# Order of logit matmuls, logit evacuation and second-layernorm refinement within the pair pipeline, with a separate order for the draining steps

A Trainium2 kernel in raw Bass, reviewed for correctness before it was run.

## The reference

~~~python
import numpy as np
import jax
import jax.numpy as jnp
def _softmax(x, axis=-1):
    return jax.nn.softmax(x, axis=axis)
def _gelu(x):
    return jax.nn.gelu(x, approximate=True)
def _silu(x):
    return jax.nn.silu(x)
def _sigmoid(x):
    return jax.nn.sigmoid(x)
def _layernorm(x, axis=-1, eps=1e-05):
    m = jnp.mean(x, axis=axis, keepdims=True)
    v = jnp.var(x, axis=axis, keepdims=True)
    return (x - m) / jnp.sqrt(v + eps)
def _scatter_add(tgt, idx, src, axis=0):
    return tgt.at[idx].add(src)
def _segment_sum(src, seg, n):
    return jax.ops.segment_sum(src, seg, n)
kernel_name = 'mk_flamingo_gated_d1_seqx_r8_5a0d71'
def setup_inputs(seed: int=0):
    np.random.seed(seed)
    _w = jnp.asarray
    def _rec_inputs():
        import jax
        import jax.numpy as jnp
        _rk = jax.random.key(seed)
        x = 7.22e-05 + 1 * jax.random.normal(jax.random.fold_in(_rk, 1), (32, 64, 512), jnp.float32)
        _lenS = 64 - jax.random.randint(jax.random.fold_in(_rk, 7), (32,), 0, max(1, 64 // 4) + 1, jnp.int32)
        _lenS2 = 64 - jax.random.randint(jax.random.fold_in(_rk, 8), (32,), 0, max(1, 64 // 4) + 1, jnp.int32)
        _ctx_4096P = jax.random.normal(jax.random.fold_in(_rk, 11), (32, 16, 512), jnp.float32)
        _ctx_4096c = jax.random.dirichlet(jax.random.fold_in(_rk, 511), 0.3 * jnp.ones((16,), jnp.float32), (32, 64))
        _ctx_4096t = jnp.einsum('bsk,bkd->bsd', _ctx_4096c, _ctx_4096P)
        _ctx_4096t = _ctx_4096t * jax.lax.rsqrt(jnp.mean(jnp.square(_ctx_4096t)) + 1e-12) * 0.953939
        ctx_4096 = 4.13588e-05 + 0.999923 * (_ctx_4096t + 0.3 * jax.random.normal(jax.random.fold_in(_rk, 611), (32, 64, 512), jnp.float32))
        _g = jax.random.normal(jax.random.fold_in(_rk, 9001), (2, 1), jnp.float32)
        _g = jnp.sign(_g) * jnp.maximum(jnp.abs(_g), 1.0) + (_g == 0) * 1.0
        g_xattn = _g[0]
        g_ffn = _g[1]
        return (x, ctx_4096, g_xattn, g_ffn)
    x, ctx_4096, g_xattn, g_ffn = _rec_inputs()
    def _L0_xattn_setup():
        import jax, jax.numpy as jnp
        import numpy as np
        HEADS = 8
        WINDOW = 16
        def _pointwise(W, b, t):
            return jnp.einsum('oc,bct->bot', W, t) + b[None, :, None]
        key = jax.random.key(seed)
        ks = jax.random.split(key, 10)
        B, C, T = (4, 64, 512)
        s = 0.02
        return {'x': jax.random.normal(ks[0], (B, C, T), jnp.float32), 'cond': jax.random.normal(ks[1], (B, C, T), jnp.float32), 'Wq': jax.random.normal(ks[2], (C, C), jnp.float32) * s, 'bq': jnp.zeros((C,), jnp.float32), 'Wk': jax.random.normal(ks[3], (C, C), jnp.float32) * s, 'bk': jnp.zeros((C,), jnp.float32), 'Wv': jax.random.normal(ks[4], (C, C), jnp.float32) * s, 'bv': jnp.zeros((C,), jnp.float32), 'Wo': jax.random.normal(ks[5], (C, C), jnp.float32) * s, 'bo': jnp.zeros((C,), jnp.float32)}
    _L0_xattn_all = _L0_xattn_setup()
    _L0_xattn_in = {k: v for k, v in _L0_xattn_all.items() if k in ('Wq', 'bq', 'Wk', 'bk', 'Wv', 'bv', 'Wo', 'bo')}
    del _L0_xattn_all
    def _L0_ffn_setup():
        import jax, jax.numpy as jnp
        import numpy as np
        N_STREAMS = 4
        DIM = 128
        SINKHORN_ITERS = 50
        SINKHORN_TAU = 0.1
        RMS_EPS = 1.1920929e-07
        def sinkhorn_log(logits, num_iters=SINKHORN_ITERS, tau=SINKHORN_TAU):
            Z = logits / tau
            u0 = jnp.zeros(Z.shape[:-1], Z.dtype)
            v0 = jnp.zeros_like(u0)
            def step(carry, _):
                u, v = carry
                u = -jax.nn.logsumexp(Z + v[..., None, :], axis=-1)
                v = -jax.nn.logsumexp(Z + u[..., :, None], axis=-2)
                return ((u, v), None)
            (u, v), _ = jax.lax.scan(step, (u0, v0), None, length=num_iters)
            return jnp.exp(Z + u[..., :, None] + v[..., None, :])
        key = jax.random.key(seed)
        ks = jax.random.split(key, 6)
        B, T = (4, 256)
        n, C = (N_STREAMS, DIM)
        wd = n * C
        x = jax.random.normal(ks[0], (B, T, wd), dtype=jnp.float32)
        W_res = 0.01 * jax.random.normal(ks[1], (n * n, wd), dtype=jnp.float32)
        W_pre = 0.01 * jax.random.normal(ks[2], (n, wd), dtype=jnp.float32)
        W_post = 0.01 * jax.random.normal(ks[3], (n, wd), dtype=jnp.float32)
        H_res_base = jnp.full((n, n), -0.5, dtype=jnp.float32)
        H_res_base = H_res_base.at[jnp.arange(n), jnp.arange(n)].set(0.0)
        H_pre_base = jnp.zeros((n,), dtype=jnp.float32).at[0].set(1.0)
        H_post_base = jnp.zeros((n,), dtype=jnp.float32)
        gate = jnp.array([5.0], dtype=jnp.float32)
        W_branch = 1.0 / np.sqrt(C) * jax.random.normal(ks[4], (C, C), dtype=jnp.float32)
        return {'x': x, 'W_res': W_res, 'W_pre': W_pre, 'W_post': W_post, 'H_res_base': H_res_base, 'H_pre_base': H_pre_base, 'H_post_base': H_post_base, 'gate': gate, 'W_branch': W_branch}
    _L0_ffn_all = _L0_ffn_setup()
    _L0_ffn_in = {k: v for k, v in _L0_ffn_all.items() if k in ('W_res', 'W_pre', 'W_post', 'H_res_base', 'H_pre_base', 'H_post_base', 'gate', 'W_branch')}
    del _L0_ffn_all
    return {'x': x, 'ctx_4096': ctx_4096, 'g_xattn': g_xattn, 'g_ffn': g_ffn, 'L0_xattn_Wq': _L0_xattn_in['Wq'], 'L0_xattn_bq': _L0_xattn_in['bq'], 'L0_xattn_Wk': _L0_xattn_in['Wk'], 'L0_xattn_bk': _L0_xattn_in['bk'], 'L0_xattn_Wv': _L0_xattn_in['Wv'], 'L0_xattn_bv': _L0_xattn_in['bv'], 'L0_xattn_Wo': _L0_xattn_in['Wo'], 'L0_xattn_bo': _L0_xattn_in['bo'], 'L0_ffn_W_res': _L0_ffn_in['W_res'], 'L0_ffn_W_pre': _L0_ffn_in['W_pre'], 'L0_ffn_W_post': _L0_ffn_in['W_post'], 'L0_ffn_H_res_base': _L0_ffn_in['H_res_base'], 'L0_ffn_H_pre_base': _L0_ffn_in['H_pre_base'], 'L0_ffn_H_post_base': _L0_ffn_in['H_post_base'], 'L0_ffn_gate': _L0_ffn_in['gate'], 'L0_ffn_W_branch': _L0_ffn_in['W_branch']}
def reference(x, ctx_4096, g_xattn, g_ffn, L0_xattn_Wq, L0_xattn_bq, L0_xattn_Wk, L0_xattn_bk, L0_xattn_Wv, L0_xattn_bv, L0_xattn_Wo, L0_xattn_bo, L0_ffn_W_res, L0_ffn_W_pre, L0_ffn_W_post, L0_ffn_H_res_base, L0_ffn_H_pre_base, L0_ffn_H_post_base, L0_ffn_gate, L0_ffn_W_branch):
    import jax
    import jax.numpy as jnp
    def _L0_xattn_ref(x, cond, Wq, bq, Wk, bk, Wv, bv, Wo, bo):
        import jax, jax.numpy as jnp
        import numpy as np
        HEADS = 8
        WINDOW = 16
        def _pointwise(W, b, t):
            return jnp.einsum('oc,bct->bot', W, t) + b[None, :, None]
        B, C, T = x.shape
        H, W = (HEADS, WINDOW)
        hd = C // H
        scale = hd ** (-0.5)
        pad_left = W // 2
        pad_right = W - pad_left - 1
        q = _pointwise(Wq, bq, x)
        k = _pointwise(Wk, bk, cond)
        v = _pointwise(Wv, bv, cond)
        k = jnp.pad(k, ((0, 0), (0, 0), (pad_left, pad_right)))
        v = jnp.pad(v, ((0, 0), (0, 0), (pad_left, pad_right)))
        idx = jnp.arange(T)[:, None] + jnp.arange(W)[None, :]
        k_win = k[:, :, idx].reshape(B, H, hd, T, W)
        v_win = v[:, :, idx].reshape(B, H, hd, T, W)
        qh = q.reshape(B, H, hd, T)
        dots = jnp.einsum('bhdt,bhdtw->bhtw', qh, k_win) * scale
        attn = jax.nn.softmax(dots, axis=-1)
        out = jnp.einsum('bhtw,bhdtw->bhdt', attn, v_win)
        out = out.reshape(B, C, T)
        return _pointwise(Wo, bo, out)
    def _L0_ffn_ref(x, W_res, W_pre, W_post, H_res_base, H_pre_base, H_post_base, gate, W_branch):
        import jax, jax.numpy as jnp
        import numpy as np
        N_STREAMS = 4
        DIM = 128
        SINKHORN_ITERS = 50
        SINKHORN_TAU = 0.1
        RMS_EPS = 1.1920929e-07
        def sinkhorn_log(logits, num_iters=SINKHORN_ITERS, tau=SINKHORN_TAU):
            Z = logits / tau
            u0 = jnp.zeros(Z.shape[:-1], Z.dtype)
            v0 = jnp.zeros_like(u0)
            def step(carry, _):
                u, v = carry
                u = -jax.nn.logsumexp(Z + v[..., None, :], axis=-1)
                v = -jax.nn.logsumexp(Z + u[..., :, None], axis=-2)
                return ((u, v), None)
            (u, v), _ = jax.lax.scan(step, (u0, v0), None, length=num_iters)
            return jnp.exp(Z + u[..., :, None] + v[..., None, :])
        B, T, nC = x.shape
        n = N_STREAMS
        C = nC // n
        x_norm = x * jax.lax.rsqrt(jnp.mean(x * x, axis=-1, keepdims=True) + RMS_EPS)
        H_res_logits = (x_norm @ W_res.T).reshape(B, T, n, n) + H_res_base
        H_pre_logits = x_norm @ W_pre.T + H_pre_base
        H_post_logits = x_norm @ W_post.T + H_post_base
        H_res = sinkhorn_log(H_res_logits)
        H_pre = jax.nn.softmax(H_pre_logits, axis=-1)
        H_post = jax.nn.softmax(H_post_logits, axis=-1)
        g = jax.nn.sigmoid(gate)[0]
        I = jnp.eye(n, dtype=H_res.dtype)
        H_res = (1.0 - g) * I + g * H_res
        x_streams = x.reshape(B, T, n, C)
        x_pre = jnp.einsum('btnc,btn->btc', x_streams, H_pre)
        y = x_pre @ W_branch
        x_mixed = jnp.einsum('btij,btjc->btic', H_res, x_streams)
        y_distributed = jnp.einsum('btc,btn->btnc', y, H_post)
        return (x_mixed + y_distributed).reshape(B, T, nC)
    x = x + jnp.tanh(g_xattn[0]) * _L0_xattn_ref(_layernorm(x, axis=-1), ctx_4096, L0_xattn_Wq, L0_xattn_bq, L0_xattn_Wk, L0_xattn_bk, L0_xattn_Wv, L0_xattn_bv, L0_xattn_Wo, L0_xattn_bo)
    x = x + jnp.tanh(g_ffn[0]) * _L0_ffn_ref(_layernorm(x, axis=-1), L0_ffn_W_res, L0_ffn_W_pre, L0_ffn_W_post, L0_ffn_H_res_base, L0_ffn_H_pre_base, L0_ffn_H_post_base, L0_ffn_gate, L0_ffn_W_branch)
    return x
_drawn_inputs = setup_inputs
def setup_inputs(seed=0):
    import zlib
    import numpy as np
    out = dict(_drawn_inputs(seed))
    spreads = {'L0_xattn_bq': (0.0, 0.8),
     'L0_xattn_bk': (0.0, 2.0),
     'L0_xattn_bv': (0.0, 0.642),
     'L0_xattn_bo': (0.0, 0.1),
     'L0_ffn_H_post_base': (0.0, 0.335)}
    factors = {'ctx_4096': 8.0, 'L0_xattn_Wq': 8.0, 'L0_xattn_Wk': 8.0, 'L0_xattn_Wv': 8.0}
    for name, (base, spread) in spreads.items():
        noise = np.random.default_rng([zlib.crc32(name.encode()), seed]).standard_normal(out[name].shape)
        drawn = base * np.exp(spread * noise) if base else spread * noise
        out[name] = jnp.asarray(drawn.astype(out[name].dtype))
    for name, factor in factors.items():
        out[name] = (out[name] * factor).astype(out[name].dtype)
    return out
~~~

## The kernel before

This version passed the check below.

Parts that the change does not touch are left out, as marked.

~~~python
from contextlib import ExitStack
import numpy as np
import concourse.bass as bass
from concourse import mybir
F32 = mybir.dt.float32
BF16 = mybir.dt.bfloat16
ALU = mybir.AluOpType
ACT = mybir.ActivationFunctionType
AX = mybir.AxisListType
P = 128
B, C, T = 32, 64, 512
HEADS, WINDOW = 8, 16
HD = C // HEADS
SCALE = float(HD) ** -0.5
PAD = WINDOW // 2
U, V = 4, 4
TB = 32
NTB = T // TB
KW = 48
NBLK = NTB + 1
TP = NBLK * TB
VW = TB + 1
PAIRS = B // 2
GT = 4
NG = NTB // GT
GROUPS = PAIRS * NG
NS, DIM = 4, 128
NTOK = B * C
TILES = NTOK * NS // P
QT = P // TB
NLOG = NS * NS + 2 * NS
NG1 = NS + 1
ITERS = 50
TAU = 0.1
LN_EPS = 1e-5
RMS_EPS = 1.1920929e-07
NEG = -1e30
LIFT = 2.0 ** 100
LN_LIFT = 100 * float(np.log(2.0))
C_BQ, C_BK, C_BV, C_BO, C_GX, C_GF, C_GATE, C_BASE = 0, 1, 2, 3, 4, 5, 6, 7
NSMALL = C_BASE + NLOG
K_ID, K_MASK, K_TOK, K_HEAD = 0, P, P + KW, 2 * P + KW
NCONST = K_HEAD + V
NPICK = NS * P + 2 * (NS - 1)
HALVES = 2 * (ITERS - 1)
STREAMS = 3
UNROLL = 7
assert (ITERS - 1) % UNROLL == 0
class Step:
    def __init__(self, i, c, per=2):
        self.i, self.c, self.per, self.fixed = i, c, per, isinstance(i, int)
    def at(self, off):
        return Step(self.i, self.c + off, self.per)
    def exists(self):
        return not self.fixed or 0 <= self.p < PAIRS
    @property
    def p(self):
# ... lines 58 to 61 left out
    @property
    def uses(self):
        return self.i * (self.per // 2) + (self.c // 2 + 1)
class Group:
    def __init__(self, step, g):
        self.step, self.g = step.at(g // NG), g % NG
    def at(self, off):
        return Group(self.step, self.g + off)
    def exists(self):
        return self.step.exists()
    @property
    def n(self):
        return self.step.i * (2 * NG) + (self.step.c * NG + self.g)
    @property
    def b(self):
        return self.g % 2
def build(nc, x, ctxin, small, consts, pick_rows, w4, wl, wb, out, xn_dram):
    with ExitStack() as ctx:
        def sb(name, shape, dt=F32):
            return ctx.enter_context(nc.sbuf_tensor(name, shape, dt))
        def pb(name, shape):
            return ctx.enter_context(nc.psum_tensor(name, shape, F32))
        def sem(name):
            return ctx.enter_context(nc.semaphore(name))
# ... lines 86 to 117 left out
        o_c = [sb(f"o_c{b}", [P, T]) for b in range(2)]
        x2 = [sb(f"x2_{b}", [P, T]) for b in range(2)]
        stats2 = sb("stats2", [P, 6])
        mv2 = [sb(f"mv2_{b}", [P, 2]) for b in range(2)]
        ln2 = [sb(f"ln2_{b}", [P, 4]) for b in range(2)]
        xn2 = [sb(f"xn2_{b}", [P, T]) for b in range(2)]
        mv_all = sb("mv_all", [P, PAIRS, 2])
        xr_all = sb("xr_all", [P, PAIRS, QT * DIM])
        xr_t = [sb(f"xr_t{b}", [P, QT * P]) for b in range(2)]
        z_all = sb("z_all", [P, PAIRS, QT * DIM])
        logit = sb("logit", [P, PAIRS, NLOG])
        s_ps = [pb(f"s_ps{b}", [P, 2, 512]) for b in range(2)]
        o_ps = pb("o_ps", [P, GT, 256])
        l_ps = o_ps[:, 0, U * VW:U * VW + NLOG]
        a_ps = pb("a_ps", [P, 512])
        b_ps = pb("b_ps", [P, 512])
        NZERO = 13
# ... lines 135 to 138 left out
        x_ld, c_ld, r_ld = sem2("x_ld"), sem2("c_ld"), sem2("r_ld")
        vx, xn_st = sem2("vx"), sem2("xn_st")
        st1_raw, st1, ln1_a, y1, nw1, xn_rdy = (sem(s) for s in ("st1_raw", "st1", "ln1_a", "y1", "nw1", "xn_rdy"))
        q_mm, k_mm, v_mm, q_ev, k_ev, v_ev, vt = (sem(s) for s in ("q_mm", "k_mm", "v_mm", "q_ev", "k_ev", "v_ev", "vt"))
        sc, mx, sub, ex, tr, pv, dn, rd, ov, nrm = (
            sem(s) for s in ("sc", "mx", "sub", "ex", "tr", "pv", "dn", "rd", "ov", "nrm"))
        oc, wo, xres, x2_rdy = sem("oc"), sem("wo"), sem("xres"), sem("x2_rdy")
        st2_raw, st2, mvc, ln2_a, y2, nw2, xn2_rdy = (
            sem(s) for s in ("st2_raw", "st2", "mvc", "ln2_a", "y2", "nw2", "xn2_rdy"))
        xt_mm, xt_ev, l_mm, l_ev, z_mm, z_ev = (sem(s) for s in ("xt_mm", "xt_ev", "l_mm", "l_ev", "z_mm", "z_ev"))
        def settle(eng):
            eng.sem_inc(settled, 1)
        def run_pairs(eng, program, after_first=lambda: None):
# ... lines 152 to 163 left out
            program(Step(PAIRS // 2 + 1, 0))
        def row(t, s):
            return t[:, bass.ds(s.p, 1), :].rearrange("p a n -> p (a n)")
        x_pair = x.rearrange("(q b) c t -> q (b c) t", b=2)
# ... lines 168 to 203 left out
        def flat(t):
            return t[:].rearrange("p a b -> p (a b)") if len(t.shape) == 3 else t[:].rearrange("p a b c -> p (a b c)")
        out_rows = out.rearrange("b c n -> (b c) n").rearrange("(q t r) (j n) -> q (r j) t n", t=QT, r=TB, j=NS)
        m_ps = [s_ps[0][:, 0, :], s_ps[1][:, 0, :], s_ps[0][:, 1, :], s_ps[1][:, 1, :]]
# ... lines 208 to 220 left out
        def tiles(t):
            return t.rearrange("p (t n) -> p t n", t=QT)
        def refine_and_apply(eng, s, mv, ln, step, src, dst, done):
            var, y, t = mv[:, 1:2], ln[:, 1:2], ln[:, 2:3]
            settle(eng)
# ... lines 226 to 235 left out
        def normalise_input(eng, s2):
            eng.wait_ge(y1, s2.p + 1)
            if s2.at(-2).exists():
                eng.wait_ge(q_mm, s2.p - 1)
            refine_and_apply(eng, s2, mv1[s2.b], ln1[s2.b], nw1, x_in[s2.b][:], xn[s2.b][:], xn_rdy)
        with nc.Block() as block:
            @block.sync
            def _(sp):
# ... lines 244 to 257 left out
                def pair(s):
# ... lines 259 to 270 left out
                    if m2.exists():
                        sp.wait_ge(xn2_rdy, m2.p + 1)
                        sp.dma_start(pick(xn_pair, m2), xn2[m2.b][:]).then_inc(xn_st[m2.b], 16)
                    if s1.exists():
                        sp.wait_ge(vt, s1.p + 1)
                        settle(sp)
                        last = Group(s1.at(-2), NG - 1)
                        if s1.fixed and s1.p == 0:
                            sp.wait_ge(cleared, 3)
                        if last.exists():
                            sp.wait_ge(pv, last.n + 1)
                        for u in range(U):
                            r = slice(TB * u, TB * u + TB)
                            sp.dma_start(v_bd[s1.b][r, u, :, :], v_t[s1.b][r, :, :]).then_inc(vx[s1.b], 16)
                run_pairs(sp, pair)
                for stored in xn_st:
                    sp.wait_ge(stored, 16 * PAIRS // 2)
                for k in range(4):
# ... lines 289 to 291 left out
                def store(s):
                    sp.wait_ge(out_rdy, s.p + 1)
                    settle(sp)
                    sp.dma_start(pick_tile(out_rows, s), tiles(row(z_all, s))).then_inc(out_st, 16)
                run_mix(sp, store)
                sp.wait_ge(out_st, 16 * PAIRS)
            @block.tensor
            def _(pe):
                pe.wait_ge(w_ld, 16)
                def scores(n):
                    s = n.step
                    if n.g == 0 and s.fixed and s.p == 0:
                        pe.wait_ge(const_rdy, 2)
                        pe.wait_ge(zeroed, NZERO)
                        pe.wait_ge(const_ld, 16)
                    if n.g == 0:
                        pe.wait_ge(q_ev, s.p + 1)
                        pe.wait_ge(k_ev, s.p + 1)
                    if n.at(-2).exists():
                        pe.wait_ge(sub, n.n - 1)
                    for h in range(2):
                        bank = s_ps[n.b][:, h, 0:2 * V * KW]
                        pe.matmul(bank, ident_bf[:], mask_bf[:].unsqueeze(1).broadcast_to([P, 2 * V, KW]),
                                  start=True, stop=False, skip_group_check=True)
                        for e in range(2):
                            tb = n.g * GT + 2 * h + e
                            t0 = tb * TB
                            mm = pe.matmul(s_ps[n.b][:, h, e * V * KW:(e + 1) * V * KW],
                                           q_bd[s.b][:, tb].rearrange("p u t -> p (u t)"),
                                           k_bd[s.b][:, :, t0:t0 + KW], start=False, stop=(e == 1), skip_group_check=True)
                    mm.then_inc(sc, 1)
                def values(n):
                    s = n.step
                    if n.g == 0:
                        pe.wait_ge(vx[s.b], s.uses * 16 * U)
                    pe.wait_ge(tr, n.n + 1)
                    if n.at(-1).exists():
                        pe.wait_ge(ov, n.n)
                    for e in range(GT):
                        for k in range(2):
                            mm = pe.matmul(o_ps[:, e, 0:U * VW], prob_t[n.b][:, k, e, :],
                                           v_bd[s.b][:, :, n.g * GT + e + k, :], start=(k == 0), stop=(k == 1))
                    mm.then_inc(pv, 1)
                def rows_transposed(m, s1):
                    pe.wait_ge(xn2_rdy, m.p + 1)
                    if s1.exists():
                        pe.wait_ge(v_ev, s1.p + 1)
                    else:
                        pe.wait_ge(z_ev, m.p)
                    for j in range(NS):
                        mm = pe.transpose(a_ps[:, j * P:(j + 1) * P], xn2[m.b][:, j * P:(j + 1) * P], ident)
                    mm.then_inc(xt_mm, 1)
                def logits(m):
                    if m.fixed and m.p == 0:
                        pe.wait_ge(wf_ld, 32)
                    pe.wait_ge(xt_ev, m.p + 1)
                    before = Group(m, 3 * NG - 2)
                    pe.wait_ge(ov, before.n + 1 if before.exists() else GROUPS)
                    for j in range(NS):
                        mm = pe.matmul(l_ps, xr_t[m.b][:, j:QT * P:NS], wl_sb[:, j, :],
                                       start=(j == 0), stop=(j == NS - 1))
                    mm.then_inc(l_mm, 1)
                def branch(m, s1):
                    if s1.exists():
                        pe.wait_ge(q_ev, s1.p + 1)
                    for t in range(QT):
                        mm = pe.matmul(a_ps[:, t * DIM:(t + 1) * DIM], xr_t[m.b][:, t * P:(t + 1) * P], wb_sb[:],
                                       start=True, stop=True)
                    mm.then_inc(z_mm, 1)
                def pair(s):
                    s1, m1, m2, m3 = s.at(1), s.at(-1), s.at(-2), s.at(-3)
                    for g in range(NG):
                        n = Group(s, g)
                        if n.exists():
                            scores(n)
                        if g == 1 and m3.exists():
                            logits(m3)
                        if n.at(-2).exists():
                            values(n.at(-2))
                        if g == 3 and m2.exists():
                            rows_transposed(m2, s1)
                        if g == 3 and m1.exists():
                            pe.wait_ge(oc, m1.p + 1)
                            if s1.exists():
                                pe.wait_ge(k_ev, s1.p + 1)
                            pe.matmul(b_ps[:], w4_sb[:, 3, :], o_c[m1.b][:], start=True, stop=True).then_inc(wo, 1)
                        if g == 0 and s1.exists():
                            pe.wait_ge(xn_rdy, s1.p + 1)
                            if m3.exists():
                                pe.wait_ge(xt_ev, m3.p + 1)
                            elif s.exists():
                                pe.wait_ge(v_ev, s.p + 1)
                            pe.matmul(a_ps[:], w4_sb[:, 0, :], xn[s1.b][:], start=True, stop=True).then_inc(q_mm, 1)
                        if g == 1 and s1.exists():
                            pe.wait_ge(c_ld[s1.b], s1.uses * 16)
                            if m2.exists():
                                pe.wait_ge(x2_rdy, m2.p + 1)
                            elif s.exists():
                                pe.wait_ge(k_ev, s.p + 1)
                            pe.matmul(b_ps[:], w4_sb[:, 1, :], ctx_in[s1.b][:], start=True, stop=True).then_inc(k_mm, 1)
                        if g == 1 and m3.exists():
                            branch(m3, s1)
                        if g == 2 and s1.exists():
                            if m3.exists():
                                pe.wait_ge(z_ev, m3.p + 1)
                            else:
                                pe.wait_ge(q_ev, s1.p + 1)
                            pe.matmul(a_ps[:], w4_sb[:, 2, :], ctx_in[s1.b][:], start=True, stop=True).then_inc(v_mm, 1)
                run_pairs(pe, pair)
                pe.wait_ge(sub, GROUPS)
                pe.wait_ge(z_ev, PAIRS)
                pe.wait_ge(l_ev, PAIRS)
                def to_rows(src, n, dst, done):
                    for t in range(QT):
                        for j in range(NS):
                            c0 = t * P + NS - 1 - j
                            mm = pe.matmul(dst[:, t * PAIRS * n:(t + 1) * PAIRS * n].rearrange("p (a k) -> p a k", k=n),
                                           pick_sb[:, c0:c0 + P], src[:, :, j, :], start=(j == 0), stop=(j == NS - 1))
                    mm.then_inc(done, 1)
                def branch_mixed(s):
                    pe.wait_ge(g_rdy, s.p + 1)
                    if s.at(-2).exists():
                        pe.wait_ge(gz_ev, s.p - 1)
                    for t in range(QT):
                        mm = pe.matmul(m_ps[s.b][:, t * DIM:(t + 1) * DIM], gbd[s.b][:, t].rearrange("p a i -> p (a i)"),
                                       row(z_all, s)[:, t * DIM:(t + 1) * DIM], start=True, stop=True)
                    mm.then_inc(gz_mm, 1)
                def rows_mixed(s):
                    pe.wait_ge(h_rdy[s.b], s.uses)
                    if s.at(-4).exists():
                        pe.wait_ge(out_rdy, s.p - 3)
                    for t in range(QT):
                        mm = pe.matmul(m_ps[s.c % 4][:, t * DIM:(t + 1) * DIM],
                                       h_bd[s.c % 4][:, t].rearrange("p a i -> p (a i)"),
                                       row(xr_all, s)[:, t * DIM:(t + 1) * DIM], start=True, stop=True)
                    mm.then_inc(hx_mm, 1)
                pe.wait_ge(pick_ld, 16)
# ... lines 429 to 437 left out
            def _(v):
# ... lines 439 to 448 left out
                def clear():
                    v.wait_ge(const_ld, 16)
                    v.tensor_copy(ident_bf[:], ident).then_inc(const_rdy, 1)
                    v.tensor_copy(mask_bf[:], consts_sb[:, K_MASK:K_MASK + KW]).then_inc(const_rdy, 1)
                    v.wait_ge(act_g, 3)
                    v.tensor_scalar(gains[:, 6:7], gains[:, 2:3], 1.0, None, ALU.add).then_inc(vec_g, 1)
                    v.wait_ge(vec_g, 1)
                    v.reciprocal(gains[:, 7:8], gains[:, 6:7]).then_inc(vec_g, 1)
                    v.wait_ge(vec_g, 2)
                    v.tensor_tensor(gains[:, 4:5], gains[:, 7:8], gains[:, 1:2], ALU.mult).then_inc(vec_g, 1)
                    v.wait_ge(vec_g, 3)
                    v.tensor_tensor(gains[:, 5:6], gains[:, 1:2], gains[:, 4:5], ALU.subtract).then_inc(gain_rdy, 1)
                    v.wait_ge(small_ld, 16)
                    v.tensor_tensor(gains[:, 3:4], gains[:, 0:1], small_sb[:, C_BO:C_BO + 1],
                                    ALU.mult).then_inc(gain_rdy, 1)
                    v.tensor_tensor(bk_head[:], head_mask, small_sb[:, C_BK:C_BK + 1].broadcast_to([P, V]),
                                    ALU.mult).then_inc(gain_rdy, 1)
                    v.wait_ge(gain_rdy, 3)
                    v.wait_ge(zeroed, NZERO)
                    for t in (v_bd[0], q_bd[1], v_bd[1]):
                        v.memset(t[:], 0.0).then_inc(cleared, 1)
                def pair(s):
                    s2, s1, m1, m2, m3 = s.at(2), s.at(1), s.at(-1), s.at(-2), s.at(-3)
                    for g in range(NG):
                        n = Group(s, g)
                        if g == 3 and s2.fixed and s2.p == 0:
                            normalise_input(v, s2)
                        if g == 2 and s.fixed and s.p == PAIRS + 1:
                            deviations()
                        if g == 3 and m1.exists():
                            v.wait_ge(nrm, m1.p * NG + NG)
                            if m1.at(-2).exists():
                                v.wait_ge(wo, m1.p - 1)
                            v.transpose(o_c[m1.b][:], o_t[m1.b][:].rearrange("p a d -> p (a d)")).then_inc(oc, 1)
                        if n.exists():
                            scores = s_ps[n.b][:, :, 0:2 * V * KW].rearrange("p h (a k) -> p h a k", k=KW)
                            v.wait_ge(sc, n.n + 1)
                            v.tensor_reduce(negmax[n.b][:].rearrange("p (h a) -> p h a", h=2), scores,
                                            AX.X, ALU.max, negate=True).then_inc(mx, 1)
                            v.wait_ge(mx, n.n + 1)
                            if n.at(-2).exists():
                                v.wait_ge(tr, n.n - 1)
                            v.tensor_tensor(prob[n.b][:, :, 0:KW].rearrange("p (h a) k -> p h a k", h=2), scores,
                                            negmax[n.b][:].rearrange("p (h a) -> p h a", h=2).unsqueeze(3)
                                            .broadcast_to([P, 2, 2 * V, KW]), ALU.add).then_inc(sub, 1)
                        if g == 1 and m2.exists():
                            v.wait_ge(y2, m2.p + 1)
                            if m2.at(-2).exists():
                                v.wait_ge(xn_st[m2.b], (m2.uses - 1) * 16)
                                v.wait_ge(xt_mm, m2.p - 1)
                            refine_and_apply(v, m2, mv2[m2.b], ln2[m2.b], nw2, x2[m2.b][:], xn2[m2.b][:], xn2_rdy)
                        if n.at(-3).exists():
                            m = n.at(-3)
                            v.wait_ge(dn, m.n + 1)
                            if m.at(-2).exists():
                                v.wait_ge(nrm, m.n - 1)
                            v.reciprocal(rden[m.b][:], den[m.b][:]).then_inc(rd, 1)
                        if n.at(-1).exists():
                            m = n.at(-1)
                            v.wait_ge(ex, m.n + 1)
                            if m.at(-2).exists():
                                v.wait_ge(pv, m.n - 1)
                            v.transpose(prob_t[m.b][:].rearrange("p k e (a t) -> p k (e a) t", t=TB),
                                        prob[m.b][:].rearrange("p a (k s) -> p k a s", k=2)).then_inc(tr, 1)
                        if g == 2 and s2.exists():
                            v.wait_ge(x_ld[s2.b], s2.uses * 16)
                            if s.at(1).exists():
                                v.wait_ge(st1, s2.p)
                            v.bn_stats(stats1[:], x_in[s2.b][:]).then_inc(st1_raw, 1)
                            v.wait_ge(st1_raw, s2.p + 1)
                            if s.exists():
                                v.wait_ge(xn_rdy, s.p + 1)
                            settle(v)
                            v.bn_aggr(mv1[s2.b][:], stats1[:]).then_inc(st1, 1)
                        if g == 3 and s1.exists():
                            v.wait_ge(v_ev, s1.p + 1)
                            if m1.exists():
                                v.wait_ge(vx[s1.b], (s1.uses - 1) * 16 * U)
                            v.transpose(v_t[s1.b][:, :, 0:TB], v_sb[s1.b][:].rearrange("p (a t) -> p a t", t=TB))\
                                .then_inc(vt, 1)
                        if g == 0 and m2.exists():
                            v.wait_ge(wo, m2.p + 1)
                            v.wait_ge(xres, m2.p + 1)
                            if m2.at(-2).exists():
                                v.wait_ge(xn2_rdy, m2.p - 1)
                            v.scalar_tensor_tensor(x2[m2.b][:], b_ps[:], gains[:, 0:1], x_res[m2.b][:],
                                                   ALU.mult, ALU.add).then_inc(x2_rdy, 1)
                            v.wait_ge(x2_rdy, m2.p + 1)
                            if m3.exists():
                                v.wait_ge(mvc, m2.p)
                            v.bn_stats(stats2[:], x2[m2.b][:]).then_inc(st2_raw, 1)
                            v.wait_ge(st2_raw, m2.p + 1)
                            settle(v)
                            v.bn_aggr(mv2[m2.b][:], stats2[:]).then_inc(st2, 1)
                            v.wait_ge(st2, m2.p + 1)
                            v.tensor_copy(row(mv_all, m2), mv2[m2.b][:]).then_inc(mvc, 1)
                n = [0]
                def link(ins, name=None):
                    n[0] += 1
                    ins.then_inc(vec_b, 1)
                    v.wait_ge(vec_b, n[0])
                    assert name is None or VB[name] == n[0], (name, n[0])
                def newton(arg, dst):
                    y, t, w = tok[:, 1, :], tok[:, 0, :], tok[:, 2, :]
                    link(v.tensor_tensor(t, arg, y, ALU.mult))
                    link(v.tensor_tensor(w, t, y, ALU.mult))
                    link(v.tensor_scalar(t, w, -0.5, 1.5, ALU.mult, ALU.add))
                    link(v.tensor_tensor(dst, t, y, ALU.mult))
                rstd, rrms, std, diag, w = (tok[:, k, :] for k in (3, 4, 5, 6, 7))
                var, mean = mv_all[:, :, 1], mv_all[:, :, 0]
# ... lines 559 to 569 left out
                run_pairs(v, pair, clear)
                v.wait_ge(l_ev, PAIRS)
                link(v.tensor_tensor(logit[:], logit[:], rrms.unsqueeze(2).broadcast_to([P, PAIRS, NLOG]), ALU.mult))
                link(v.tensor_tensor(logit[:], logit[:], small_sb[:, C_BASE:C_BASE + NLOG].unsqueeze(1)
                                     .broadcast_to([P, PAIRS, NLOG]), ALU.add))
                zl = logit[:, :, 0:NS * NS].rearrange("p a (i j) -> p a i j", i=NS)
                link(v.tensor_reduce(sums[:], zl, AX.X, ALU.max))
                link(v.tensor_tensor(m4[:], zl, over_j(sums, whole), ALU.subtract), "z_sub")
                gl = logit[:, :, NS * NS:].rearrange("p a (k n) -> p a k n", k=2)
                gate_shape = [P, PAIRS, 2, NS]
                link(v.tensor_reduce(gates_m[:, 0], gl, AX.X, ALU.max))
# ... lines 581 to 639 left out
                def rows_out(s):
                    v.wait_ge(hx_mm, s.p + 1)
                    v.wait_ge(y_rdy, s.p + 1)
                    v.tensor_tensor(row(z_all, s), m_ps[s.c % 4], row(z_all, s), ALU.add).then_inc(out_rdy, 1)
                def mix_pair(s):
                    if s.b == 0:
# ... lines 646 to 654 left out
            def _(a):
                a.wait_ge(small_ld, 16)
                a.activation(gains[:, 0:1], small_sb[:, C_GX:C_GX + 1], ACT.Tanh).then_inc(act_g, 1)
                a.activation(gains[:, 1:2], small_sb[:, C_GF:C_GF + 1], ACT.Tanh).then_inc(act_g, 1)
                a.preload_act_table_set("natural_log_exp_and_others")
                a.activation(gains[:, 2:3], small_sb[:, C_GATE:C_GATE + 1], ACT.Exp, scale=-1.0).then_inc(act_g, 1)
                def pair(s):
                    s2, s1, m2, m3 = s.at(2), s.at(1), s.at(-2), s.at(-3)
                    for g in range(NG):
                        n = Group(s, g)
                        if g == 1 and s1.exists():
                            a.wait_ge(q_mm, s1.p + 1)
                            if s1.fixed and s1.p < 2:
                                a.wait_ge(cleared if s1.p else zeroed, 3 if s1.p else NZERO)
                            if s1.at(-2).exists():
                                a.wait_ge(sc, s1.at(-1).p * NG)
                            for u in range(U):
                                r = slice(TB * u, TB * u + TB)
                                ins = a.activation(q_bd[s1.b][r, :, u, :],
                                                   a_ps[r, :].rearrange("p (a t) -> p a t", t=TB),
                                                   ACT.Identity, bias=small_sb[r, C_BQ:C_BQ + 1])
                            ins.then_inc(q_ev, 1)
                        if g == 2 and m3.exists():
                            a.wait_ge(z_mm, m3.p + 1)
                            a.copy(row(z_all, m3), a_ps[:]).then_inc(z_ev, 1)
                        if g == 2 and s1.exists():
                            a.wait_ge(k_mm, s1.p + 1)
                            if s1.fixed and s1.p == 0:
                                a.wait_ge(gain_rdy, 3)
                                a.wait_ge(const_ld, 16)
                            for h in range(V):
                                ins = a.activation(k_bd[s1.b][:, h, PAD:PAD + T], b_ps[:], ACT.Identity,
                                                   scale=head_mask[:, h:h + 1], bias=bk_head[:, h:h + 1])
                            ins.then_inc(k_ev, 1)
                        if g == 3 and s1.exists():
                            a.wait_ge(v_mm, s1.p + 1)
                            if s1.at(-2).exists():
                                a.wait_ge(vt, s1.p - 1)
                            a.activation(v_sb[s1.b][:, PAD:PAD + T], a_ps[:], ACT.Identity,
                                         bias=small_sb[:, C_BV:C_BV + 1]).then_inc(v_ev, 1)
                        if g == 3 and s2.exists():
                            a.wait_ge(st1, s2.p + 1)
                            if s.exists():
                                a.wait_ge(xn_rdy, s.p + 1)
                            a.activation(ln1[s2.b][:, 0:1], mv1[s2.b][:, 1:2], ACT.Ln, bias=LN_EPS).then_inc(ln1_a, 1)
                            a.wait_ge(ln1_a, s2.p + 1)
                            a.activation(ln1[s2.b][:, 1:2], ln1[s2.b][:, 0:1], ACT.Exp, scale=-0.5).then_inc(y1, 1)
                        if g == 3 and m2.exists():
                            a.wait_ge(xt_mm, m2.p + 1)
                            if m2.at(-2).exists():
                                a.wait_ge(z_mm, m2.p - 1)
                            a.copy(xr_t[m2.b][:].rearrange("p (k j) -> p j k", j=NS),
                                   a_ps[:].rearrange("p (j k) -> p j k", j=NS)).then_inc(xt_ev, 1)
                        if g == 2 and s.fixed and s.p == PAIRS + 1:
                            deviations()
                        if n.exists():
                            a.wait_ge(sub, n.n + 1)
                            a.activation(prob[n.b][:, :, 0:KW], prob[n.b][:, :, 0:KW], ACT.Exp, scale=SCALE).then_inc(ex, 1)
                        if g == 1 and m3.exists():
                            a.wait_ge(l_mm, m3.p + 1)
                            if n.at(-2).exists():
                                a.wait_ge(pv, n.n - 1)
                            a.copy(row(logit, m3), l_ps).then_inc(l_ev, 1)
                        if n.at(-2).exists():
                            m = n.at(-2)
                            a.wait_ge(pv, m.n + 1)
                            if m.at(-2).exists():
                                a.wait_ge(rd, m.n - 1)
                            o_all = o_ps[:, :, 0:U * VW].rearrange("p e (u w) -> p e u w", w=VW)
                            a.copy(den[m.b][:], o_all[:, :, :, TB]).then_inc(dn, 1)
                            if m.g == 0 and m.step.at(-2).exists():
                                a.wait_ge(oc, m.step.p - 1)
                            for h in range(V):
                                r = slice(TB * h, TB * h + TB)
                                dst = o_t[m.step.b][r, m.g * GT * U:(m.g + 1) * GT * U, :]
                                ins = a.copy(dst.rearrange("p (e u) d -> p e u d", u=U),
                                             o_all[r, :, :, h * HD:(h + 1) * HD])
                            ins.then_inc(ov, 1)
                        if g == 0 and m2.exists():
                            a.wait_ge(st2, m2.p + 1)
                            if m2.at(-2).exists():
                                a.wait_ge(xn2_rdy, m2.p - 1)
                            a.activation(ln2[m2.b][:, 0:1], mv2[m2.b][:, 1:2], ACT.Ln, bias=LN_EPS).then_inc(ln2_a, 1)
                            a.wait_ge(ln2_a, m2.p + 1)
                            a.activation(ln2[m2.b][:, 1:2], ln2[m2.b][:, 0:1], ACT.Exp, scale=-0.5).then_inc(y2, 1)
                done = [0]
                def answer(ins):
                    done[0] += 1
                    ins.then_inc(act_b, 1)
                    return done[0]
                def after(name):
                    a.wait_ge(vec_b, VB[name])
                def ln_exp(src, bias):
                    a.wait_ge(act_b, answer(a.activation(tok[:, 0, :], src, ACT.Ln, bias=bias)))
                    answer(a.activation(tok[:, 1, :], tok[:, 0, :], ACT.Exp, scale=-0.5))
                def deviations():
                    a.wait_ge(mvc, PAIRS)
                    ln_exp(mv_all[:, :, 1], LN_EPS)
                    after("w")
                    ln_exp(tok[:, 7, :], 0.0)
                run_pairs(a, pair)
                after("z_sub")
                answer(a.activation(e4[:], m4[:], ACT.Exp, scale=1.0 / TAU))
                after("gates_sub")
                answer(a.activation(gates[:], gates[:], ACT.Exp))
                after("row_sum")
                answer(a.activation(lns[:], sums[:], ACT.Ln))
# ... lines 762 to 784 left out
                def copy_branch(s):
                    a.wait_ge(gz_mm, s.p + 1)
                    a.copy(row(z_all, s), m_ps[s.b]).then_inc(gz_ev, 1)
                def seven(i, copies=False):
                    for it in range(UNROLL):
# ... lines 790 to 793 left out
                a.wait_ge(g_mv, 1)
                a.copy(flat(g_row), a_ps[:, 0:QT * PAIRS * NG1]).then_inc(g_row_rdy, 1)
                seven(1)
                with a.Fori(2, 2 + PAIRS // 4) as i:
# ... lines 798 to 800 left out
                a.wait_ge(h_mv, 1)
                a.copy(flat(h_row), b_ps[:, 0:QT * PAIRS * NS]).then_inc(h_row_rdy, 1)
            @block.gpsimd
            def _(pool):
                pool.memset(q_bd[0][:], 0.0).then_inc(zeroed, 1)
                def pair(s):
                    s2, m1 = s.at(2), s.at(-1)
                    for g in range(NG):
                        n = Group(s, g)
                        if g == 3 and s2.exists() and not (s2.fixed and s2.p == 0):
                            normalise_input(pool, s2)
                        if n.at(-3).exists():
                            m = n.at(-3)
                            pool.wait_ge(ov, m.n + 1)
                            pool.wait_ge(rd, m.n + 1)
                            o = o_t[m.step.b][:, m.g * GT * U:(m.g + 1) * GT * U, :]
                            pool.tensor_tensor(o, o, rden[m.b][:].rearrange("p e u -> p (e u)").unsqueeze(2)
                                               .broadcast_to([P, GT * U, HD]), ALU.mult).then_inc(nrm, 1)
                        if g == 0 and m1.exists():
                            if m1.fixed and m1.p == 0:
                                pool.wait_ge(gain_rdy, 3)
                            pool.wait_ge(r_ld[m1.b], m1.uses * 16)
                            settle(pool)
                            pool.tensor_scalar(x_res[m1.b][:], x_res[m1.b][:], gains[:, 3:4], None,
# ... lines 825 to 832 left out
                def add_mean(s):
                    pool.wait_ge(gz_ev, s.p + 1)
                    y = tiles(row(z_all, s))
                    pool.tensor_tensor(y, y, of_pair(g_row, s, slice(NS, NG1)).broadcast_to([P, QT, DIM]),
                                       ALU.add).then_inc(y_rdy, 1)
# ... lines 838 to 850 left out
VB = {"w": 10, "z_sub": 18, "gates_sub": 20, "row_sum": 21, "col_sub": 24, "col_sum": 27, "col_ln": 30, "g": 32, "h": 34}
def kernel(**inputs):
# ... lines 853 to 887 left out
    aps = [nc.dram_tensor(k, val.shape, F32, kind="ExternalInput").ap() for k, val in arrays.items()]
    out = nc.dram_tensor("out", (B, C, T), F32, kind="ExternalOutput").ap()
    xn_dram = nc.dram_tensor("xn_scratch", (NTOK, T), F32, kind="Internal").ap()
# ... lines 891 to 894 left out
~~~

## The change

The change shortens the attention pipeline's critical path at sub-step `g == 1`. VectorE now does the softmax reciprocal and the probability transpose before the second layernorm's refinement, so the next `values` matmuls need not wait behind row work. In the draining steps (`s.p >= PAIRS`), where no scores are left, TensorE issues the last `values` before `logits`, and `logits` waits for all `GROUPS` outputs before reusing the shared `o_ps` bank. ScalarE evacuates those late logits from a place of their own earlier in the sub-step, and the steady-state path keeps its former waits.

~~~diff
--- before.py
+++ after.py
@@ -340,14 +340,13 @@
                         pe.wait_ge(z_ev, m.p)
                     for j in range(NS):
                         mm = pe.transpose(a_ps[:, j * P:(j + 1) * P], xn2[m.b][:, j * P:(j + 1) * P], ident)
                     mm.then_inc(xt_mm, 1)
-                def logits(m):
+                def logits(m, outputs):
                     if m.fixed and m.p == 0:
                         pe.wait_ge(wf_ld, 32)
                     pe.wait_ge(xt_ev, m.p + 1)
-                    before = Group(m, 3 * NG - 2)
-                    pe.wait_ge(ov, before.n + 1 if before.exists() else GROUPS)
+                    pe.wait_ge(ov, outputs)
                     for j in range(NS):
                         mm = pe.matmul(l_ps, xr_t[m.b][:, j:QT * P:NS], wl_sb[:, j, :],
                                        start=(j == 0), stop=(j == NS - 1))
                     mm.then_inc(l_mm, 1)
@@ -363,12 +362,15 @@
                     for g in range(NG):
                         n = Group(s, g)
                         if n.exists():
                             scores(n)
-                        if g == 1 and m3.exists():
-                            logits(m3)
+                        draining = s.fixed and s.p >= PAIRS
+                        if g == 1 and m3.exists() and not draining:
+                            logits(m3, Group(m3, 3 * NG - 2).n + 1)
                         if n.at(-2).exists():
                             values(n.at(-2))
+                        if g == 1 and m3.exists() and draining:
+                            logits(m3, GROUPS)
                         if g == 3 and m2.exists():
                             rows_transposed(m2, s1)
                         if g == 3 and m1.exists():
                             pe.wait_ge(oc, m1.p + 1)
@@ -490,14 +492,8 @@
                                 v.wait_ge(tr, n.n - 1)
                             v.tensor_tensor(prob[n.b][:, :, 0:KW].rearrange("p (h a) k -> p h a k", h=2), scores,
                                             negmax[n.b][:].rearrange("p (h a) -> p h a", h=2).unsqueeze(3)
                                             .broadcast_to([P, 2, 2 * V, KW]), ALU.add).then_inc(sub, 1)
-                        if g == 1 and m2.exists():
-                            v.wait_ge(y2, m2.p + 1)
-                            if m2.at(-2).exists():
-                                v.wait_ge(xn_st[m2.b], (m2.uses - 1) * 16)
-                                v.wait_ge(xt_mm, m2.p - 1)
-                            refine_and_apply(v, m2, mv2[m2.b], ln2[m2.b], nw2, x2[m2.b][:], xn2[m2.b][:], xn2_rdy)
                         if n.at(-3).exists():
                             m = n.at(-3)
                             v.wait_ge(dn, m.n + 1)
                             if m.at(-2).exists():
@@ -509,8 +505,14 @@
                             if m.at(-2).exists():
                                 v.wait_ge(pv, m.n - 1)
                             v.transpose(prob_t[m.b][:].rearrange("p k e (a t) -> p k (e a) t", t=TB),
                                         prob[m.b][:].rearrange("p a (k s) -> p k a s", k=2)).then_inc(tr, 1)
+                        if g == 1 and m2.exists():
+                            v.wait_ge(y2, m2.p + 1)
+                            if m2.at(-2).exists():
+                                v.wait_ge(xn_st[m2.b], (m2.uses - 1) * 16)
+                                v.wait_ge(xt_mm, m2.p - 1)
+                            refine_and_apply(v, m2, mv2[m2.b], ln2[m2.b], nw2, x2[m2.b][:], xn2[m2.b][:], xn2_rdy)
                         if g == 2 and s2.exists():
                             v.wait_ge(x_ld[s2.b], s2.uses * 16)
                             if s.at(1).exists():
                                 v.wait_ge(st1, s2.p)
@@ -698,8 +700,11 @@
                                 a.wait_ge(xn_rdy, s.p + 1)
                             a.activation(ln1[s2.b][:, 0:1], mv1[s2.b][:, 1:2], ACT.Ln, bias=LN_EPS).then_inc(ln1_a, 1)
                             a.wait_ge(ln1_a, s2.p + 1)
                             a.activation(ln1[s2.b][:, 1:2], ln1[s2.b][:, 0:1], ACT.Exp, scale=-0.5).then_inc(y1, 1)
+                        if g == 1 and m3.exists() and draining:
+                            a.wait_ge(l_mm, m3.p + 1)
+                            a.copy(row(logit, m3), l_ps).then_inc(l_ev, 1)
                         if g == 3 and m2.exists():
                             a.wait_ge(xt_mm, m2.p + 1)
                             if m2.at(-2).exists():
                                 a.wait_ge(z_mm, m2.p - 1)
@@ -709,12 +714,12 @@
                             deviations()
                         if n.exists():
                             a.wait_ge(sub, n.n + 1)
                             a.activation(prob[n.b][:, :, 0:KW], prob[n.b][:, :, 0:KW], ACT.Exp, scale=SCALE).then_inc(ex, 1)
-                        if g == 1 and m3.exists():
+                        draining = s.fixed and s.p >= PAIRS
+                        if g == 1 and m3.exists() and not draining:
                             a.wait_ge(l_mm, m3.p + 1)
-                            if n.at(-2).exists():
-                                a.wait_ge(pv, n.n - 1)
+                            a.wait_ge(pv, n.n - 1)
                             a.copy(row(logit, m3), l_ps).then_inc(l_ev, 1)
                         if n.at(-2).exists():
                             m = n.at(-2)
                             a.wait_ge(pv, m.n + 1)
~~~

## The check

The check is the build for the chip, then a run in the instruction-level simulator with its race detector on. The run must end, and the outputs must be finite and agree with the reference within bounds. The ways it can end:

A. it passes
B. a data race: two accesses to the same memory (SBUF, PSUM or DRAM) that nothing orders, a PSUM bank conflict among them
C. a semaphore race: a wait that different increments can meet, or an increment or clear that is not ordered with a wait and can change what the wait sees
D. deadlock or hang: instructions wait on each other for ever, whether the build finds the cycle, the simulator stops, or the run times out
E. NaN or inf turns up in an output or on the way
F. wrong values: finite, but they differ from the reference by more than the check allows
G. a read of memory that was never written or still holds another tile's data, or an access out of bounds
H. the build refuses the kernel: no space, an operand or instruction that the hardware rules do not allow, or a check of the builder such as low-precision accumulation
I. the chip stops the program with an error

## The review, before the run

Numbers: `PAIRS` = 16, `NG` = 4, `GROUPS` = 64. `Group.n` counts `step.i * (2 * NG) + (step.c * NG + self.g)`, so pair p, sub-step g is group 4p+g. The last call, `Step(PAIRS // 2 + 1, 0)`, is p = 18. Draining therefore covers p = 16, 17 and 18, with m3 = 13, 14 and 15.

**Drain order, PE against ACT (riskiest).** `l_ps` is a slice of `o_ps[:, 0, ...]`, so logits share a bank with the `values` output. Three counters tie the engines together:
- `pv`: PE to ACT.
- `ov`: ACT to PE, one increment per group, at the end of ACT's `n.at(-2)` block.
- `l_mm`: PE to ACT.

Trace p = 16, g = 1, where n = 65 and `n.at(-2)` is group 63 (pair 15, g = 3), which exists.

PE:
- `values(63)` waits `tr >= 64` and `ov >= 63`. ACT reached `ov` = 63 at p = 16, g = 0 with group 62. `pv` becomes 64.
- `logits(m3, GROUPS)` needs `xt_ev >= 14`, which p = 15, g = 3 supplied. It then executes `pe.wait_ge(ov, outputs)` with outputs = 64.

ACT, same sub-step in program order:
- The new block `if g == 1 and m3.exists() and draining:` stands before the `n.at(-2)` block. It runs `a.wait_ge(l_mm, m3.p + 1)`, that is `l_mm >= 14`.
- Logits for pairs 0 to 12 have run by then, so `l_mm` is 13. The 14th increment comes only from the PE `logits` call above.
- The increment taking `ov` from 63 to 64 is the `ins.then_inc(ov, 1)` for group 63, later in this same ACT sub-step.

PE waits for `ov` = 64, which ACT issues only after `l_mm` = 14, which PE issues only after `ov` = 64. Both streams are in order, and neither semaphore has another producer in the code shown. This is a closed cycle.

The old code avoided it. At p = 16 `before` was group 62, so PE waited only for `ov >= 63`, issued logits, then `values(63)`. ACT waited `pv >= 64`, copied the logits, then evacuated group 63. The new PE order needs ACT to evacuate group 63 first, but the drain copy went ahead of that block. At p = 17 and 18 no `n.at(-2)` exists and `ov` would already be 64, so p = 16 is the only bad trip.

**Steady path.** For p = 3 to 15, `Group(m3, 3 * NG - 2)` always exists, so PE's target is unchanged. ACT's now unconditional `a.wait_ge(pv, n.n - 1)` matches the old conditional one. Safe.

**Python scoping in ACT.** `draining` is read above its assignment, but `g == 1` short-circuits at g = 0 and the g = 0 trip assigns it. No unbound local.

**VectorE move.** `refine_and_apply` for m2 now follows the transpose of group n-1.
- That transpose waits on `ex` for (p, 0), issued in ACT's g = 0 trip.
- `y2` also comes from ACT's g = 0 trip, so neither wait needs the refinement.
- Consumers of `xn2_rdy` for this pair are the sync store and PE's `rows_transposed` at g = 3, both later.
- Reuse of `xn2` is still guarded by `xn_st` and `xt_mm`; reuse of `x2` and `ln2` by `xn2_rdy`.

No new race or cycle there.

**PSUM.** If the drain did proceed, `ov >= 64` would clear all ACT reads of `o_ps` before logits overwrite the bank, and no `values` would follow. The bank order itself is sound.

**Shapes, dtypes, numerics.** No operand changes and no new buffers, so builder refusal, unwritten reads and wrong values have no new source.

Least trusted place: ACT's draining copy at p = 16, g = 1, placed ahead of the evacuation that `logits(m3, GROUPS)` waits for.

Chances: A 3%, B 2%, C 1%, D 91%, E 0.5%, F 1%, G 0.5%, H 1%, I 0%.

Forecast: D.

## The result

The version deadlocked.

~~~text
DeadlockException: Deadlock detected!
simulate(): machine quiescent with 38 timeline(s) still parked — deadlock:
  core 0 I-1075: parked on DeviceAcquire { device: Engine { engine: PE, component: WAIT_STAGE }, role: OTHER, parts: DeviceParts { mask: 65535, mode: 0 } }
  core 0 I-1075: parked on SemWait { wait: SyncWait { sync_type: semaphore, id: 142, ant_name: Some("ov"), wait_mode: sem_ge_imm, wait_value: Some(64), wait_reg: None }, receive_overhead_ns: 29 }
  core 0 I-1076: parked on DeviceAcquire { device: Engine { engine: PE, component: WAIT_STAGE }, role: OTHER, parts: DeviceParts { mask: 65535, mode: 0 } }
  core 0 I-1077: parked on DeviceAcquire { device: Engine { engine: PE, component: WAIT_STAGE }, role: OTHER, parts: DeviceParts { mask: 65535, mode: 0 } }
  core 0 I-1078: parked on DeviceAcquire { device: Engine { engine: PE, component: WAIT_STAGE }, role: OTHER, parts: DeviceParts { mask: 65535, mode: 0 } }
  core 0 I-1079: parked on DeviceAcquire { device: Engine { engine: PE, component: WAIT_STAGE }, role: OTHER, parts: DeviceParts { mask: 65535, mode: 0 } }
  core 0 I-1080: parked on DeviceAcquire { device: Engine { engine: PE, component: WAIT_STAGE }, role: OTHER, parts: DeviceParts { mask: 65535, mode: 0 } }
  core 0 I-1081: parked on DeviceAcquire { device: Engine { engine: PE, component: WAIT_STAGE }, role: OTHER, parts: DeviceParts { mask: 65535, mode: 0 } }
  core 0 I-1082: parked on DeviceAcquire { device: Engine { engine: PE, component: WAIT_STAGE }, role: OTHER, parts: DeviceParts { mask: 65535, mode: 0 } }
  core 0 I-2170: parked on SemWait { wait: SyncWait { sync_type: semaphore, id: 140, ant_name: Some("dn"), wait_mode: sem_ge_imm, wait_value: Some(64), wait_reg: None }, receive_overhead_ns: 11 }
  core 0 I-229: parked on SemWait { wait: SyncWait { sync_type: semaphore, id: 154, ant_name: Some("xn2_rdy"), wait_mode: sem_ge_imm, wait_value: Some(16), wait_reg: None }, receive_overhead_ns: 0 }
  core 0 I-3165: parked on SemWait { wait: SyncWait { sync_type: semaphore, id: 157, ant_name: Some("l_mm"), wait_mode: sem_ge_imm, wait_value: Some(14), wait_reg: None }, receive_overhead_ns: 8 }
  core 0 I-3167: parked on DeviceAcquire { device: Engine { engine: Activation, component: WAIT_STAGE }, role: OTHER, parts: DeviceParts { mask: 65535, mode: 0 } }
  core 0 I-4264: parked on SemWait { wait: SyncWait { sync_type: semaphore, id: 142, ant_name: Some("ov"), wait_mode: sem_ge_imm, wait_value: Some(64), wait_reg: None }, receive_overhead_ns: 8 }
  Core 0: ACT waits for PE, PE waits for ACT.
[cut]
~~~

## The repair

A later version passed the same check. Against the failing version:

~~~diff
--- before.py
+++ after.py
@@ -695,21 +695,18 @@
                             a.activation(v_sb[s1.b][:, PAD:PAD + T], a_ps[:], ACT.Identity,
                                          bias=small_sb[:, C_BV:C_BV + 1]).then_inc(v_ev, 1)
                         if g == 3 and s2.exists():
                             a.wait_ge(st1, s2.p + 1)
                             if s.exists():
                                 a.wait_ge(xn_rdy, s.p + 1)
                             a.activation(ln1[s2.b][:, 0:1], mv1[s2.b][:, 1:2], ACT.Ln, bias=LN_EPS).then_inc(ln1_a, 1)
                             a.wait_ge(ln1_a, s2.p + 1)
                             a.activation(ln1[s2.b][:, 1:2], ln1[s2.b][:, 0:1], ACT.Exp, scale=-0.5).then_inc(y1, 1)
-                        if g == 1 and m3.exists() and draining:
-                            a.wait_ge(l_mm, m3.p + 1)
-                            a.copy(row(logit, m3), l_ps).then_inc(l_ev, 1)
                         if g == 3 and m2.exists():
                             a.wait_ge(xt_mm, m2.p + 1)
                             if m2.at(-2).exists():
                                 a.wait_ge(z_mm, m2.p - 1)
                             a.copy(xr_t[m2.b][:].rearrange("p (k j) -> p j k", j=NS),
                                    a_ps[:].rearrange("p (j k) -> p j k", j=NS)).then_inc(xt_ev, 1)
                         if g == 2 and s.fixed and s.p == PAIRS + 1:
                             deviations()
                         if n.exists():
@@ -729,18 +726,21 @@
                             a.copy(den[m.b][:], o_all[:, :, :, TB]).then_inc(dn, 1)
                             if m.g == 0 and m.step.at(-2).exists():
                                 a.wait_ge(oc, m.step.p - 1)
                             for h in range(V):
                                 r = slice(TB * h, TB * h + TB)
                                 dst = o_t[m.step.b][r, m.g * GT * U:(m.g + 1) * GT * U, :]
                                 ins = a.copy(dst.rearrange("p (e u) d -> p e u d", u=U),
                                              o_all[r, :, :, h * HD:(h + 1) * HD])
                             ins.then_inc(ov, 1)
+                        if g == 1 and m3.exists() and draining:
+                            a.wait_ge(l_mm, m3.p + 1)
+                            a.copy(row(logit, m3), l_ps).then_inc(l_ev, 1)
                         if g == 0 and m2.exists():
                             a.wait_ge(st2, m2.p + 1)
                             if m2.at(-2).exists():
                                 a.wait_ge(xn2_rdy, m2.p - 1)
                             a.activation(ln2[m2.b][:, 0:1], mv2[m2.b][:, 1:2], ACT.Ln, bias=LN_EPS).then_inc(ln2_a, 1)
                             a.wait_ge(ln2_a, m2.p + 1)
                             a.activation(ln2[m2.b][:, 1:2], ln2[m2.b][:, 0:1], ACT.Exp, scale=-0.5).then_inc(y2, 1)
                 done = [0]
                 def answer(ins):
~~~

## Which parts matter

Each of these was run through the same check:

- only the part of the repair at lines 704 to 706 (from `if g == 1 and m3.exists() and draining:`) of the failing version: deadlocked, as before
- only the part of the repair at lines 738 to 738 (from `if g == 0 and m2.exists():`) of the failing version: deadlocked, as before

## Why

**The fault.** The change reversed the order of `values` and `logits` on TensorE in the draining steps. ScalarE kept its logit copy ahead of the evacuation that the new TensorE order depends on.

Count the trip. Group n of pair p at sub-step g is 4p + g, and there are 64 groups. At p = 16, g = 1, m3 is pair 13 and `n.at(-2)` is group 63, the last one.

TensorE in code order:
- `values(n.at(-2))` for group 63 comes first. Its wait `ov >= 63` is met by ScalarE's trip at p = 16, g = 0, which evacuates group 62. It raises `pv` to 64.
- `logits(m3, GROUPS)` comes next. Its `pe.wait_ge(ov, outputs)` asks for 64. Only after that do its matmuls run and `mm.then_inc(l_mm, 1)` raise `l_mm` from 13 to 14.

ScalarE in code order, same trip:
- The block `if g == 1 and m3.exists() and draining:` comes first. It executes `a.wait_ge(l_mm, m3.p + 1)`, which asks for 14.
- The `n.at(-2)` block comes later. Its `ins.then_inc(ov, 1)` for group 63 is the 64th increment of `ov`.

TensorE holds `l_mm` = 14 behind its wait for `ov` = 64. ScalarE holds `ov` = 64 behind its wait for `l_mm` = 14. Both streams run in order, so neither moves.

**The message.** It shows these two waits: `ov` with value 64 at PE, `l_mm` with value 14, and "ACT waits for PE, PE waits for ACT." The value 64 at PE also shows that the draining branch was taken, since the steady formula gives 63 for pair 13.

The other waits follow from the stopped ScalarE:
- `dn` 64 is VectorE's reciprocal for group 63, and `dn` is raised in the same unreached block.
- The second `ov` 64 is GpSimd's normalisation of group 63.
- `xn2_rdy` 16 is the store of pair 15, whose refinement VectorE reaches only at p = 17.

**The repair.** It takes the three-line draining copy out of its early place and puts it after the `n.at(-2)` block. ScalarE then evacuates group 63 first, `ov` reaches 64, the logits run, and `l_mm` reaches 14. This cures the cycle: the order of the two engines agrees again, and no wait is weakened.

The run of parts shows that both halves are needed.
- Adding the late copy alone leaves the early wait standing, and the run still deadlocked.
- Removing the early copy alone also deadlocked. The code gives a reason: no copy is left for pairs 13 to 15, so `l_ev` stops at 13, while `pe.wait_ge(l_ev, PAIRS)` and `v.wait_ge(l_ev, PAIRS)` ask for 16. The message of that run is not shown, so this reason is read from the code.

The repair leaves the moved `refine_and_apply` on VectorE, the new order on TensorE and the now unconditional `a.wait_ge(pv, n.n - 1)` as they were, and that version passed. They are not faults in themselves. The TensorE order closed the cycle because ScalarE did not follow it.

**Not settled.** The stop at p = 16 hides p = 17 and p = 18. By the code their `ov` wait would already be met. Restoring the old TensorE order and its old `ov` target, with the ScalarE order left as it is, should by the code also break this cycle, but it would not be a repair: the draining copy lost its `pv` wait, so its read of `l_ps` would be unordered with the writes of `values` for group 63 to the same bank. This was not run.

## On a chip

A chip would hang too: each engine runs its own stream and meets the others only through semaphores, and these two waits can never be satisfied. This rests on the code and on the Trainium skill's "Debugging Trainium Hangs", which gives an unsatisfiable set of semaphore waits as a cause of kernel hangs; no chip run is shown.

## The review in hindsight

The review was right: it named the trip, and the values and engines that the message then printed. The deciding step was to write down both engines' program order for p = 16, g = 1, and to find that "The increment taking `ov` from 63 to 64 is the `ins.then_inc(ov, 1)` for group 63, later in this same ACT sub-step." Comparing with the old target of 63 then showed why the earlier version ran.

One remark is loose: "`ov >= 64` would clear all ACT reads of `o_ps` before logits overwrite the bank". The logit copies are themselves ScalarE reads of that bank, and `ov` does not count them. One wait that keeps the logits of pair 14 off a pending copy of pair 13 is `pe.wait_ge(xt_ev, m.p + 1)`: the value 15 comes from ScalarE at p = 16, g = 3, after the copy at p = 16, g = 1. The conclusion holds, but such a line should have been quoted.

## What to carry to other kernels

When a change swaps two steps on one engine, write the matching steps of every partner engine beside it, in code order, and check that no partner waits for the second step before it makes the increment on which the second step itself waits. Raising a wait's target, here from 63 to 64, moves the dependency to a later increment, so find the line that makes exactly that increment and see what stands before it. Do this for the prologue and drain trips separately, because the steady trips can stay sound while one boundary trip closes a cycle. When a copy with its increment is moved, removing the old one and adding the new one belong together: here each half alone still deadlocked.
